# A change to a kernel

A Trainium2 kernel in raw Bass. Each change is traced through the code before it is run; then its result is given, and at the end why.

## The inputs

From the reference program:

~~~python
kernel_name = 'mk_seq_postln_d1_jaxref_r8_0e9e3f'
~~~

The reference program's inputs, by name, type and shape:

~~~text
L0_attn_x: float32 [4, 1024, 256]
L0_attn_Wq: float32 [256, 2048]
L0_attn_Wk: float32 [256, 512]
L0_attn_Wv: float32 [256, 512]
L0_attn_Wo: float32 [2048, 256]
L0_ffn_gate_w: float32 [8, 256]
L0_ffn_w_up: float32 [704, 256]
L0_ffn_w_gate: float32 [704, 256]
L0_ffn_w_down: float32 [256, 704]
L0_ffn_up_A: float32 [8, 16, 256]
L0_ffn_up_B: float32 [8, 704, 16]
L0_ffn_gate_A: float32 [8, 16, 256]
L0_ffn_gate_B: float32 [8, 704, 16]
L0_ffn_down_A: float32 [8, 16, 704]
L0_ffn_down_B: float32 [8, 256, 16]
~~~

## The kernel

This version passes the check below. Parts that the changes do not touch are left out, as marked.

~~~python
from contextlib import ExitStack
import concourse.bass as bass
from concourse import mybir
F32 = mybir.dt.float32
F32R = mybir.dt.float32r
BF16 = mybir.dt.bfloat16
ALU = mybir.AluOpType
ACT = mybir.ActivationFunctionType
AX = mybir.AxisListType
P = 128
D = 256
DC = D // P
B, T = 4, 1024
HEADS, KV, HD, WIN = 16, 4, 128, 64
GT2 = 512
TT2 = GT2 // P
REP = HEADS // KV
GT = 256
GW = GT // WIN
NG = B * T // GT
TT = GT // P
NT = B * T // P
E, R, HID = 8, 16, 704
HC = -(-HID // P)
HPAD = HC * P
# ... lines 26 to 36 left out
HI, LO = 0, 1
# ... lines 38 to 40 left out
def need(eng, sem, count):
    if isinstance(count, int) and count <= 0:
        return
    eng.wait_ge(sem, count)
# ... lines 45 to 50 left out
def product(eng, out, stationary, moving, chunks, start=True, stop=True):
    last = None
    n = len(chunks) * len(PARTS)
    for k, c in enumerate(chunks):
        for j, (a, b) in enumerate(PARTS):
# ... lines 56 to 67 stand in the diff
    for k in range(2):
        for t in range(TT2):
            last = pe.matmul(banks[k][:, t * P:(t + 1) * P], mask_wide[:, k, t, :], ident_bf[:, :],
                             start=True, stop=True)
    return last
def expert_weights(raw, split_area, up_b, gate_b):
    w = Named()
    w.raw = carve(raw, FFN_SHAPES)
    raw_up, raw_gt, raw_up_a, raw_gt_a, raw_up_b, raw_gt_b, raw_down_a, raw_down_b, raw_down = w.raw
# ... lines 77 to 89 left out
    w.up_a, w.gate_a = parts(DC, ER), parts(DC, ER)
    w.down_a = parts(HC, ER)
    w.down_b = parts(D)
    w.up_b, w.gate_b = up_b, gate_b
# ... lines 94 to 112 left out
def select(dve, keep, step, k, first_tile, end_tile):
    tiles = slice(first_tile, end_tile)
    count = end_tile - first_tile
    top, chosen, mask_tok = keep.top, keep.chosen, keep.mask_tok
# ... lines 117 to 128 left out
    routed(dve.tensor_reduce(top[:, k, tiles], every, AX.X, ALU.max))
    routed(dve.tensor_tensor(eq, every, wide(top[:, k, tiles]), ALU.is_equal))
    routed(dve.tensor_tensor(eq, eq, orders, ALU.mult))
    routed(dve.tensor_reduce(key, eq, AX.X, ALU.max))
    routed(dve.tensor_tensor(chosen[:, k, tiles, :], eq, wide(key), ALU.is_equal))
    if k == 1:
# ... lines 135 to 141 stand in the diff
        def local(name, shape, dt=F32):
            return ctx.enter_context(nc.sbuf_tensor("attn_" + name, shape, dt))
        raw_wq = [carve(raw[:, g * RQ:], [(DC, REP * HD)])[0] for g in range(KV)]
        raw_wo = [carve(raw[:, g * RQ:], [(REP, D)])[0] for g in range(KV)]
        raw_wk, raw_wv = carve(raw[:, KV * RQ:], [(DC, KV * HD), (DC, KV * HD)])
        n_q, n_k = 2 * DC * HEADS * HD, 2 * DC * KV * HD
        wq_sb, wk_sb, wv_sb = (split_area[:, a:b].rearrange("p (a c n) -> p a c n", a=2, c=DC)
# ... lines 149 to 155 stand in the diff
        v_sb = local("v_sb", [P, GW, 2, KV * HD], F32R)
# ... lines 157 to 164 left out
        x1t_first = keep.turned[:, :, :].rearrange("p a (c n) -> p a c n", c=DC)
        o_sb = local("o_sb", [P, 2, 2, TT, REP, P], F32R)
        summed = local("summed", [P, TT, D])
        stats = local("stats", [P, TT, 6])
        mean_var = local("mean_var", [P, TT, 2])
        var_eps = local("var_eps", [P, TT])
        minus_half = keep.minus_half
        rstd = local("rstd", [P, TT])
        x1_cur = keep.x1_cur
        x1t = local("x1t", [P, DC, GT])
        mask = local("mask", [P, P])
        mask_first = local("mask_first", [P, P])
        mask_table = local("mask_table", [P, NG, WIN])
        logits, order = keep.logits, keep.order
        qp = keep.banks[0:2]
        sp = keep.banks[2:4]
        po = keep.banks[4:6]
        yp = keep.banks[6]
        mp = keep.banks[7]
        x_loaded, res_loaded = sem("x_loaded"), sem("res_loaded")
        wk_loaded, wv_loaded, gate_loaded = sem("wk_loaded"), sem("wv_loaded"), sem("gate_loaded")
        x1_stored = keep.x1_stored
# ... lines 187 to 189 left out
        w_hi, w_lo = sem("w_hi"), sem("w_lo")
# ... lines 191 to 197 stand in the diff
                                                  sem("v_carried"), sem("v_ready"))
# ... lines 199 to 205 left out
        x1t_done, x1t_copied, logit_done, logit_copied = (
            sem("x1t_done"), sem("x1t_copied"), sem("logit_done"), sem("logit_copied"))
        mask_set = sem("mask_set")
        consts_ready = sem("consts_ready")
# ... lines 210 to 228 stand in the diff
                wo_rows = wo.rearrange("(h p) n -> p h n", p=P)
                for g in range(KV):
                    sp_.dma_start(raw_wq[g], wq_rows[:, :, g * REP * HD:(g + 1) * REP * HD]).then_inc(wq_loaded[g], 16)
                    if g == 0:
                        sp_.dma_start(raw_wv, wv.rearrange("(c p) n -> p c n", p=P)).then_inc(wv_loaded, 16)
                sp_.dma_start(gate_sb[:, :, :], gate_wt.rearrange("(c p) n -> p c n", p=P)).then_inc(gate_loaded, 16)
                load_x(1)
                for g in range(KV):
                    sp_.wait_ge(w_lo, AT_WQ[g])
                    sp_.dma_start(raw_wo[g], wo_rows[:, g * REP:(g + 1) * REP, :]).then_inc(wo_loaded[g], 16)
                load_x(2)
                load_res(0)
                sp_.wait_ge(w_lo, AT_WO[-1])
                for out, src in ffn_loads:
                    sp_.dma_start(out, src).then_inc(ffn_loaded, 16)
                with sp_.Fori(1, NG - 2) as i:
# ... lines 245 to 256 stand in the diff
                def then_wait(instruction, count):
                    instruction.then_inc(filled, 1)
                    pool.wait_ge(filled, count)
                then_wait(pool.memset(ident[:, :], 0.0), 1)
                pool.affine_select(out=ident[:, :], in_=ident[:, :], compare_op=ALU.not_equal, fill=1.0,
# ... lines 262 to 297 left out
                pool.tensor_copy(keep.ident_bf[:, :], ident[:, :]).then_inc(consts_ready, 1)
# ... lines 299 to 302 left out
                def rstd_of(i):
                    pool.wait_ge(var_ready, i + 1)
                    need(pool, x1_ready, i)
                    pool.tensor_tensor(rstd[:, :], var_eps[:, :], minus_half[:, 0:TT], ALU.pow).then_inc(rstd_ready, 1)
                rstd_of(0)
                with pool.Fori(1, NG - 1) as i:
# ... lines 309 to 311 left out
                for k in range(2):
                    src = mask_tok[:, k, 0:TT2, :].rearrange("p t e -> p (t e)")
                    pool.tensor_copy(experts.first_mask_wide[:, k, :, :].rearrange("p t (e r) -> p (t e) r", r=R),
                                     src.unsqueeze(2).to_broadcast([P, TT2 * E, R])).then_inc(keep.mask_wide_ready, 1)
# ... lines 316 to 329 stand in the diff
                        pe.wait_ge(xt_lo, i + 1)
                    if isinstance(i, int) and i == 0:
                        pe.wait_ge(w_lo, AT_WQ[g])
                    for b in range(2):
                        need(pe, q_copied, 2 * s + b - 1)
# ... lines 335 to 346 left out
                def project_k(i):
                    if isinstance(i, int) and i == 0:
                        pe.wait_ge(xt_lo, 1)
                        pe.wait_ge(w_lo, AT_WK)
                    for b in range(2):
                        if not (isinstance(i, int) and i == 0):
                            pe.wait_ge(q_copied, 8 * i + b + 1)
# ... lines 354 to 358 left out
                def project_v(i):
                    for t in range(TT):
                        if isinstance(i, int) and i == 0:
                            pe.wait_ge(w_lo, AT_WV)
                            pe.wait_ge(q_copied, t + 1)
                        else:
                            pe.wait_ge(q_copied, 8 * i + 2 + t + 1)
                        product(pe, qp[t][:, :], lambda a, c: xt[:, a, c, t * P:(t + 1) * P],
                                lambda a, c: wv_sb[:, a, c, :], range(DC)).then_inc(v_done, 1)
                def scores(i, g):
                    s = 4 * i + g
                    for b in range(2):
                        need(pe, max_done, 2 * s + b - 1)
                        pe.wait_ge(q_copied, 2 * s + 2)
# ... lines 373 to 376 left out
                        for t in range(4):
                            w, pair = 2 * b + t // 2, t % 2
# ... lines 379 to 401 left out
                def project_out(i, g):
# ... lines 403 to 408 left out
                    for t in range(TT):
                        for h in range(REP):
                            last = product(pe, yp[:, t * D:(t + 1) * D],
                                           lambda a, c: o_sb[:, g % 2, a, t, h, :],
                                           lambda a, c: wo_sb[:, a, REP * g + h, :], (0,),
                                           start=(g == 0 and t == 0 and h == 0), stop=(g == KV - 1 and h == REP - 1))
# ... lines 415 to 420 stand in the diff
                                                x1_cur[:, t, c * P:(c + 1) * P], ident[:, :])
                    last.then_inc(x1t_done, 1)
                def gate_logits(i):
                    pe.wait_ge(x1t_copied, i + 1)
                    for t in range(TT):
                        for c in range(DC):
                            last = pe.matmul(mp[:, t * E:(t + 1) * E], x1t[:, c, t * P:(t + 1) * P],
                                             gate_sb[:, c, :], start=(c == 0), stop=(c == DC - 1))
                    last.then_inc(logit_done, 1)
                def group(i, first, last):
                    for g in range(KV):
                        transpose_prob(i, g)
                        if not (last and g == 3):
                            scores(i + (g + 1) // KV, (g + 1) % KV)
# ... lines 435 to 446 stand in the diff
                            if not last:
                                project_v(i + 1)
                            if not first:
                                gate_logits(i - 1)
# ... lines 451 to 457 stand in the diff
                project_v(0)
                project_q(0, 1)
                group(0, True, False)
                pe.wait_ge(gate_loaded, 16)
# ... lines 462 to 480 stand in the diff
            def _(act):
                def split_hi(out, raw):
                    act.activation(out, raw, ACT.Copy).then_inc(w_hi, 1)
                def split_experts(weights):
                    for out, src in weights:
                        act.activation(out(HI), src, ACT.Copy).then_inc(e_hi, 1)
                def prob_hi(i, g):
                    s = 4 * i + g
                    for b in range(2):
                        act.wait_ge(pt_done, 2 * s + b + 1)
                        need(act, o_done, 2 * s + b - 1)
                        act.activation(pt_sb[:, HI, 2 * b:2 * b + 2, :].rearrange("p w n -> p (w n)"),
                                       po[b][:, :], ACT.Copy).then_inc(pt_hi, 1)
# ... lines 494 to 506 left out
                def copy_q(i, g, b):
# ... lines 508 to 510 left out
                    act.activation(q_sb[:, :, 2 * b:2 * b + 2, :].rearrange("p w h q -> p h w q"),
                                   qp[b][:, :].rearrange("p (h w q) -> p h w q", h=2, w=GW),
                                   ACT.Copy).then_inc(q_copied, 1)
                def out_hi(i, g):
                    s = 4 * i + g
                    for b in range(2):
                        act.wait_ge(o_done, 2 * s + b + 1)
                        need(act, wo_done, s - 1)
                        act.activation(o_sb[:, g % 2, HI, b, :, :].rearrange("p h (w q) -> p w h q", w=2),
# ... lines 520 to 528 stand in the diff
                        act.wait_ge(k_done, 2 * i + b + 1)
                        act.activation(kt[:, 2 * b:2 * b + 2, WIN:], qp[b][:, :].rearrange("p (g n) -> p g n", g=2),
                                       ACT.Copy).then_inc(k_copied, 1)
                def v_hi_of(i):
                    need(act, v_carried, i)
                    need(act, o_done, 8 * i)
                    for t in range(TT):
                        act.wait_ge(v_done, 2 * i + t + 1)
# ... lines 537 to 542 stand in the diff
                    for g in range(KV):
                        prob_hi(i, g)
                        if last and g == KV - 1:
                            act.wait_ge(q_done, 8 * NG)
                            split_experts(experts.split_up)
# ... lines 548 to 564 left out
                        if nearly and g in (1, 3):
                            if g == 1:
                                act.wait_ge(ffn_loaded, 16 * len(ffn_loads))
                            split_experts(experts.split_b[g // 2])
                        if last and g < 2:
                            if g == 0:
                                act.wait_ge(k_done, 2 * NG)
                                act.wait_ge(v_done, 2 * NG)
# ... lines 573 to 597 left out
                with act.Fori(1, NG - 2) as i:
                    group(i, False, False)
# ... lines 600 to 608 stand in the diff
            @block.vector
            def _(dve):
                def lo_part(out, src, hi):
                    return dve.tensor_tensor(out, src, hi.bitcast(F32), ALU.subtract)
                def stand(n):
                    dve.memset(spare[:, n:n + 1], 0.0)
                def prob_lo(i, g):
                    s = 4 * i + g
                    for b in range(2):
                        dve.wait_ge(pt_hi, 2 * s + b + 1)
                        lo_part(pt_sb[:, LO, 2 * b:2 * b + 2, :].rearrange("p w n -> p (w n)"), po[b][:, :],
                                pt_sb[:, HI, 2 * b:2 * b + 2, :].rearrange("p w n -> p (w n)")).then_inc(pt_lo, 1)
# ... lines 621 to 644 left out
                def out_lo(i, g):
                    s = 4 * i + g
                    for b in range(2):
                        dve.wait_ge(o_hi, 2 * s + b + 1)
                        lo_part(o_sb[:, g % 2, LO, b, :, :].rearrange("p h (w q) -> p w h q", w=2),
                                po[b][:, :].rearrange("p (w h q) -> p w h q", w=2, h=REP),
# ... lines 651 to 658 stand in the diff
                    dve.tensor_copy(mask_first[:, 0:WIN], mask_table[:, i, :] if isinstance(i, int) else
                                    mask_table[:, bass.ds(i, 1), :].rearrange("p a k -> p (a k)")).then_inc(mask_set, 1)
                def carry_k(i):
                    dve.wait_ge(s_done, 8 * i)
                    dve.tensor_copy(kt[:, :, 0:WIN], kt[:, :, GT:]).then_inc(k_carried, 1)
# ... lines 664 to 666 left out
                def v_lo_of(i):
                    for t in range(TT):
                        dve.wait_ge(v_hi, 2 * i + t + 1)
                        lo_part(v_sb[:, 2 * t + 1, LO, :], qp[t][:, :], v_sb[:, 2 * t + 1, HI, :]).then_inc(v_lo, 1)
# ... lines 671 to 699 left out
                def copy_logits(i):
                    dve.wait_ge(logit_done, i + 1)
                    dve.tensor_copy(logits[:, bass.ds(i * (TT * E), TT * E)], mp[:, 0:TT * E]).then_inc(logit_copied, 1)
# ... lines 703 to 746 left out
                def split_experts(weights):
                    for out, src in weights:
                        splits_seen[0] += 1
                        dve.wait_ge(e_hi, splits_seen[0])
                        lo_part(out(LO), src, out(HI)).then_inc(e_lo, 1)
                def split_lo(out, raw, hi, n):
                    dve.wait_ge(w_hi, n)
                    lo_part(out, raw, hi).then_inc(w_lo, 1)
# ... lines 755 to 770 left out
                with dve.Fori(1, NG - 2) as i:
                    group(i, False, False)
                dve.wait_ge(order_ready, E)
                group(NG - 2, False, False)
# ... lines 775 to 787 stand in the diff
    with ExitStack() as ctx:
        def local(name, shape, dt=F32):
            return ctx.enter_context(nc.sbuf_tensor("ffn_" + name, shape, dt))
        up_sb, gt_sb, down_sb = experts.up, experts.gate, experts.down
# ... lines 792 to 798 stand in the diff
        z_first = local("z_first", [P, 2, 2, 2, GT2], F32R)
        z_delta = local("z_delta", [P, 2, 2, 2, GT2], F32R)
        mask_rows = local("mask_rows", [P, 2, 2, GT2])
        mask_delta = local("mask_delta", [P, GT2])
        parts = local("parts", [P, 2, 3, 2, GT2], F32R)
        y_masked = local("y_masked", [P, 2, GT2])
        y_parts = local("y_parts", [P, 2, GT2], F32R)
        summed = local("summed", [P, TT2, D])
# ... lines 807 to 819 left out
        banks = keep.banks
        pair = [(banks[2], banks[3]), (banks[0], banks[1])]
        z_bank = pair[1][1]
        yb = banks[4:6]
        ob = banks[6:8]
# ... lines 825 to 827 left out
        max_turned, max_spread, exp_done, sum_spread = (
# ... lines 829 to 835 stand in the diff
        z_done = keep.z_done
# ... lines 837 to 844 left out
        out_read, stats_done, mean_done, var_ready, rstd_ready, norm_done = (
# ... lines 846 to 851 stand in the diff
        def sums(j):
            if j == HC - 1:
                return pair[j % 2][0][HLAST:P, :], pair[j % 2][0][0:HLAST, :]
            return pair[j % 2][0][:, :], pair[j % 2][1][:, :]
        def lo_place(j, k):
            if j == HC - 1:
                return parts[HLAST:P, j % 2, k, HI, :]
            return parts[:, j % 2, k, LO, :]
# ... lines 860 to 876 left out
            group(NG2 - 1, 1)
# ... lines 878 to 886 stand in the diff
                def store(n, first=0, end=TT2):
# ... lines 888 to 897 stand in the diff
                store(NG2 - 2)
                for half in range(2):
                    store(NG2 - 1, HALF * half, HALF * (half + 1))
                sp_.wait_ge(out_stored, 16 * (NG2 + 1))
            @block.gpsimd
            def _(pool):
# ... lines 904 to 920 left out
                def second_mask(n, p):
                    pool.wait_ge(mask_copied, 2 * n + 2)
# ... lines 923 to 952 left out
                for half in range(2):
# ... lines 954 to 962 stand in the diff
                def turn_weights(n, banks):
                    pe.wait_ge(c_wide_ready, 2 * n + 2)
                    for k in range(2):
                        for t in range(TT2):
                            last = pe.transpose(banks[k][:, t * P:(t + 1) * P], c_wide[:, k, t, :], ident[:, :])
                    last.then_inc(c_done, 1)
                def low_rank_in(n, p, k):
                    if k == 1:
                        pe.wait_ge(z_masked, 4 * n + 2)
                    pe.wait_ge(x1t_lo, 2 * n + 2)
                    w = (up_a_sb, gt_a_sb)[k]
                    product(pe, z_bank[:, :], lambda a, c: w[:, a, c, :],
                            lambda a, c: x1t[p][:, a, c, :], range(DC)).then_inc(z_done, 1)
# ... lines 976 to 982 stand in the diff
                    if j == HC - 1:
                        product(pe, pair[j % 2][0][:, :], lambda a, c: up_sb[:, a, c, cols],
                                lambda a, c: x1t[p][:, a, c, :], range(DC), stop=False)
                    for k, (w, wb) in enumerate(((up_sb, up_b_sb), (gt_sb, gt_b_sb))):
                        bank_ = pair[j % 2][0 if j == HC - 1 else k]
# ... lines 988 to 1000 left out
                        if j == 0 and k == 0 and isinstance(n, int) and n == 0:
                            pe.wait_ge(soft, 1)
                            pe.transpose(ob[0][0:2 * B, 0:P], tile_max[:, :], ident[:, :]).then_inc(max_turned, 1)
# ... lines 1004 to 1027 left out
                def down(n, j):
                    u = HC * n + j
                    if j == 0:
                        need(pe, out_read, TT2 * n - HALF)
                        if isinstance(n, int) and n == 0:
                            pe.wait_ge(c_copied, 2)
# ... lines 1034 to 1052 left out
                def group(n, p):
                    first = isinstance(n, int) and n == 0
                    last = n_is_last(n)
                    for j in range(HC):
# ... lines 1057 to 1070 stand in the diff
                            before = (n, j - 1) if j > 0 else (n - 1, HC - 1)
                            down_low_rank(*before)
# ... lines 1073 to 1077 left out
                        if j == 0 and first:
                            pe.wait_ge(soft, 5)
                            pe.matmul(ob[1][:, 0:2 * B], ones[:, :], tile_sum[:, :], start=True, stop=True).then_inc(sum_spread, 1)
# ... lines 1081 to 1088 left out
                fold(NG2 - 1)
            @block.scalar
# ... lines 1091 to 1098 stand in the diff
                    act.activation(mask_rows[:, p, 0, :], banks[0][:, :], ACT.Copy).then_inc(mask_copied, 1)
                    need(act, z_masked, 4 * n)
                    need(act, second_ready, n)
                    act.activation(mask_delta[:, :], banks[1][:, :], ACT.Copy).then_inc(mask_copied, 1)
                def copy_weights(n, p, banks):
                    act.wait_ge(c_done, n + 1)
                    for k in range(2):
                        act.activation(c_rows[:, 2 * p + k, :], banks[k][:, :], ACT.Copy).then_inc(c_copied, 1)
                def z_hi_of(n, p, which, k):
                    act.wait_ge(z_masked, 4 * n + 2 * k + which + 1)
                    act.activation((z_first, z_delta)[which][:, p, k, HI, :], product_z[:, 2 * k + which, :], ACT.Copy).then_inc(z_hi, 1)
# ... lines 1110 to 1119 left out
                def part_hi_of(n, j, k):
# ... lines 1121 to 1127 left out
                    act.activation(parts[rows, j % 2, k, HI, :], gated[rows, k, :] if k < 2 else mixed_sb[rows, 0, :],
                                   ACT.Copy).then_inc(part_hi, 1)
                def y_hi_of(n):
                    act.wait_ge(y_summed, n + 1)
                    need(act, fold_done, TT2 * n)
                    act.activation(y_parts[:, HI, :], y_masked[:, 0, :], ACT.Copy).then_inc(y_hi, 1)
# ... lines 1134 to 1163 left out
                act.activation(down_sb[:, HI, :, :], experts.raw_down, ACT.Copy).then_inc(down_hi, 1)
                act.wait_ge(soft, 4)
                act.activation(top[:, :, :], top[:, :, :], ACT.Exp).then_inc(exp_done, 1)
# ... lines 1167 to 1169 left out
            def _(dve):
                def lo_part(out_, src, hi):
                    return dve.tensor_tensor(out_, src, hi.bitcast(F32), ALU.subtract)
# ... lines 1173 to 1179 stand in the diff
                        need(dve, z_gate_delta_lo, n)
                        need(dve, z_up_delta_lo, n)
                    for which in range(2):
                        m = mask_rows[:, p, 0, :] if which == 0 else mask_delta[:, :]
                        bank = pair[0][1] if k == 1 and isinstance(n, int) and n == 0 else z_bank
                        dve.tensor_tensor(product_z[:, 2 * k + which, :], bank[:, :], m, ALU.mult).then_inc(z_masked, 1)
                def z_lo_of(n, p, which, k):
# ... lines 1187 to 1189 left out
                    lo_part(both[:, LO, :], product_z[:, 2 * k + which, :], both[:, HI, :]).then_inc(done, 1)
# ... lines 1191 to 1195 left out
                def scale(n, p, j, k):
                    u = HC * n + j
                    dve.wait_ge(gate_done, 2 * u + k + 1)
                    if j == 0:
                        dve.wait_ge(c_copied, 2 * n + 2)
# ... lines 1201 to 1210 left out
                def part_lo_of(n, j, k):
# ... lines 1212 to 1214 left out
                    lo_part(lo_place(j, k), gated[rows, k, :] if k < 2 else mixed_sb[rows, 0, :],
                            parts[rows, j % 2, k, HI, :]).then_inc(part_lo, 1)
# ... lines 1217 to 1221 left out
                def y_lo_of(n):
                    dve.wait_ge(y_hi, n + 1)
                    lo_part(y_parts[:, LO, :], y_masked[:, 0, :], y_parts[:, HI, :]).then_inc(y_lo, 1)
# ... lines 1225 to 1256 left out
                def first_weights():
                    dve.wait_ge(sum_spread, 1)
                    softmax_step(dve.reciprocal(seq_inv[:, :], ob[1][:, 0:2 * B]))
                    dve.tensor_tensor(weight[:, :, :].rearrange("p k (b t) -> p (k b) t", t=TPB), by_seq,
                                      seq_inv[:, :].unsqueeze(2).to_broadcast([P, 2 * B, TPB]), ALU.mult).then_inc(weight_ready, 1)
# ... lines 1262 to 1265 left out
                def group(n, p):
                    first = isinstance(n, int) and n == 0
                    last = isinstance(n, int) and n == NG2 - 1
                    for j in range(HC):
                        gate(n, j, 0)
                        if first and j == 0:
                            dve.wait_ge(down_hi, 1)
                            lo_part(down_sb[:, LO, :, :], experts.raw_down, down_sb[:, HI, :, :]).then_inc(down_lo, 1)
# ... lines 1274 to 1304 left out
                dve.wait_ge(mask_copied, 2)
# ... lines 1306 to 1326 left out
                for half in range(2):
                    add_out(NG2 - 1, HALF * half, HALF * (half + 1))
# ... lines 1329 to 1336 stand in the diff
        def sbuf(name, shape, dt=F32):
            return ctx.enter_context(nc.sbuf_tensor(name, shape, dt))
        keep = Named()
# ... lines 1340 to 1346 stand in the diff
        keep.order, keep.key = sbuf("order", [P, E]), sbuf("key", [P, NT])
# ... lines 1348 to 1356 stand in the diff
        experts = expert_weights(raw, split_area, sbuf("up_b_sb", [P, 2, HPAD], F32R), sbuf("gt_b_sb", [P, 2, HPAD], F32R))
        def by_rows(w):
            return w.rearrange("(c p) n -> p c n", p=P)
        r_up, r_gate, r_up_a, r_gate_a, r_up_b, r_gate_b, r_down_a, r_down_b, r_down = experts.raw
        ffn_loads = [
            (r_up, by_rows(w_up)), (r_gate, by_rows(w_gate)), (r_up_a, by_rows(up_a)), (r_gate_a, by_rows(gate_a)),
            (r_up_b[:, 0, :], up_b), (r_gate_b[:, 0, :], gate_b), (r_down_b[:, 0, :], down_b),
        ]
# ... lines 1365 to 1372 stand in the diff
    from concourse.bass_utils import run_bass_kernel_spmd
    def put(name):
        return np.asarray(inputs[name])
# ... lines 1376 to 1382 stand in the diff
        "up_a": put("L0_ffn_up_A").reshape(ER, D).T, "up_b": rows_first(put("L0_ffn_up_B")),
        "gate_a": put("L0_ffn_gate_A").reshape(ER, D).T, "gate_b": rows_first(put("L0_ffn_gate_B")),
        "down_a": put("L0_ffn_down_A").reshape(ER, HID).T, "down_b": rows_first(put("L0_ffn_down_B")),
# ... lines 1386 to 1388 left out
    args = [nc.dram_tensor(name, a.shape, F32, kind="ExternalInput").ap() for name, a in arrays.items()]
    out = nc.dram_tensor("out", [B * T, D], F32, kind="ExternalOutput").ap()
# ... lines 1391 to 1393 left out
~~~

## The check

Each version is built for the chip and then run in the instruction-level simulator with its race detector on. The run must end, and the outputs must be finite and agree with the reference within bounds. A version can fail by a data race, a semaphore race, a deadlock, NaN or inf, wrong values, a read of memory that it has not written, or a refusal by the build. The simulator fills memory that was never written with NaN and refuses most reads of bytes that still belong to an earlier tile.

## Change 1, to the kernel above

~~~diff
--- before.py
+++ after.py
@@ -56,12 +56,6 @@
             m = k * len(PARTS) + j
             last = eng.matmul(out, stationary(a, c), moving(b, c), start=start and m == 0,
                               stop=stop and m == n - 1, skip_group_check=True)
-    return last
-def turn_tiles(pe, banks, tokens, ident):
-    last = None
-    for c in range(DC):
-        for t in range(TT2):
-            last = pe.transpose(banks[c][:, t * P:(t + 1) * P], tokens[:, t, c * P:(c + 1) * P], ident[:, :])
     return last
 def turn_mask_tiles(pe, banks, mask_wide, ident_bf):
     last = None
@@ -135,7 +129,7 @@
         dve.tensor_scalar(mask_tok[:, 0, tiles, :], chosen[:, 0, tiles, :], 2.0, None, ALU.mult)
         routed(dve.tensor_tensor(eq, chosen[:, 1, tiles, :], chosen[:, 0, tiles, :], ALU.subtract))
         routed(dve.tensor_scalar(mask_tok[:, 1, tiles, :], eq, 2.0, None, ALU.mult))
-def attention_phase(nc, sem, raw, split_area, experts, x, wq, wk, wv, wo, gate_wt, ffn_loads, x1_dram, keep):
+def attention_phase(nc, sem, raw, split_area, experts, x, x_t, wq, wk, wv, wo, gate_wt, ffn_loads, x1_dram, x1t_dram, keep):
     ident, ffn_loaded = keep.ident, keep.ffn_loaded
     top, mask_tok = keep.top, keep.mask_tok
     with ExitStack() as ctx:
@@ -149,7 +143,7 @@
                                for a, b in ((0, n_q), (n_q, n_q + n_k), (n_q + n_k, n_q + 2 * n_k)))
         wo_sb = local("wo_sb", [P, 2, HEADS, D], F32R)
         gate_sb = local("gate_sb", [P, DC, E])
-        x_in = local("x_in", [P, TT, D])
+        xt_raw = local("xt_raw", [P, DC, GT])
         x_res = local("x_res", [P, TT, D])
         xt = local("xt", [P, 2, DC, GT], F32R)
         kt = local("kt", [P, KV, WIN + GT])
@@ -191,7 +185,7 @@
         ident_ready, masks_ready, filled = sem("ident_ready"), sem("masks_ready"), sem("filled")
         carry_zero = sem("carry_zero")
         half_ready = sem("half_ready")
-        xt_done, xt_hi, xt_lo = sem("xt_done"), sem("xt_hi"), sem("xt_lo")
+        xt_hi, xt_lo = sem("xt_hi"), sem("xt_lo")
         q_done, q_copied = sem("q_done"), sem("q_copied")
         k_done, k_copied, k_carried = sem("k_done"), sem("k_copied"), sem("k_carried")
         v_done, v_hi, v_lo, v_carried, v_ready = (sem("v_done"), sem("v_hi"), sem("v_lo"),
@@ -210,19 +204,24 @@
         route, order_ready = keep.route, keep.order_ready
         e_hi, e_lo = sem("e_hi"), sem("e_lo")
         x_tiles = x.rearrange("(n t p) d -> n p t d", t=TT, p=P)
+        xt_tiles = x_t.rearrange("(c p) (n t) -> n p c t", p=P, t=GT)
         x1_tiles = x1_dram.rearrange("(n t p) d -> n p t d", t=TT, p=P)
+        x1t_tiles = x1t_dram.rearrange("(c p) (n t) -> n p c t", p=P, t=GT)
         with nc.Block() as block:
             @block.sync
             def _(sp_):
                 def load_x(i):
-                    need(sp_, xt_done, i)
-                    sp_.dma_start(x_in[:, :, :], x_tiles[i]).then_inc(x_loaded, 16)
+                    need(sp_, xt_lo, i)
+                    sp_.dma_start(xt_raw[:, :, :], xt_tiles[i]).then_inc(x_loaded, 16)
                 def load_res(i):
                     need(sp_, y_read, i)
                     sp_.dma_start(x_res[:, :, :], x_tiles[i]).then_inc(res_loaded, 16)
                 def store_x1(i):
                     sp_.wait_ge(x1_ready, i + 1)
                     sp_.dma_start(x1_tiles[i], x1_cur[:, :, :]).then_inc(x1_stored, 16)
+                def store_x1t(i):
+                    sp_.wait_ge(x1t_copied, i + 1)
+                    sp_.dma_start(x1t_tiles[i], x1t[:, :, :]).then_inc(keep.x1t_stored, 16)
                 load_x(0)
                 sp_.dma_start(raw_wk, wk.rearrange("(c p) n -> p c n", p=P)).then_inc(wk_loaded, 16)
                 wq_rows = wq.rearrange("(c p) n -> p c n", p=P)
@@ -245,12 +244,16 @@
                     load_x(i + 2)
                     load_res(i)
                     store_x1(i - 1)
+                    store_x1t(i - 1)
                 for i in (NG - 2, NG - 1):
                     load_res(i)
                     store_x1(i - 1)
-                sp_.dma_start(keep.x1_in[:, :, :], x1_dram.rearrange("(n t p) d -> n p t d", t=TT2, p=P)[0])\
-                    .then_inc(keep.x1_loaded, 16)
+                    store_x1t(i - 1)
+                sp_.wait_ge(keep.x1t_stored, 16 * (NG - 1))
+                sp_.dma_start(keep.x1t_in[:, :, :], x1t_dram.rearrange("(c p) (n t) -> n p c t", p=P, t=GT2)[0])\
+                    .then_inc(keep.x1t_loaded, 16)
                 store_x1(NG - 1)
+                store_x1t(NG - 1)
                 sp_.wait_ge(ffn_loaded, 16 * len(ffn_loads))
             @block.gpsimd
             def _(pool):
@@ -316,14 +319,6 @@
                 rstd_of(NG - 1)
             @block.tensor
             def _(pe):
-                def transpose_x(i):
-                    pe.wait_ge(x_loaded, 16 * (i + 1))
-                    need(pe, logit_copied, i - 2)
-                    for c in range(DC):
-                        for t in range(TT):
-                            last = pe.transpose(mp[:, (c * TT + t) * P:(c * TT + t + 1) * P],
-                                                x_in[:, t, c * P:(c + 1) * P], ident[:, :])
-                    last.then_inc(xt_done, 1)
                 def project_q(i, g):
                     s = 4 * i + g
                     if g == 0:
@@ -415,6 +410,7 @@
                     last.then_inc(wo_done, 1)
                 def transpose_x1(i):
                     pe.wait_ge(x1_ready, i + 1)
+                    need(pe, logit_copied, i)
                     for c in range(DC):
                         for t in range(TT):
                             last = pe.transpose(mp[:, (c * TT + t) * P:(c * TT + t + 1) * P],
@@ -435,12 +431,9 @@
                         if not (last and g >= 2):
                             project_q(i + (g + 2) // KV, (g + 2) % KV)
                         head_out(i, g)
-                        if g == 1 and not last:
-                            transpose_x(i + 1)
                         if g == 2:
                             if not last:
                                 project_k(i + 1)
-                                pe.wait_ge(xt_lo, i + 2)
                             if not first:
                                 transpose_x1(i - 1)
                         if g == 3:
@@ -451,7 +444,6 @@
                         if not (first and g == 0):
                             project_out(i - (g == 0), (g - 1) % KV)
                 pe.wait_ge(ident_ready, 1)
-                transpose_x(0)
                 project_k(0)
                 project_q(0, 0)
                 scores(0, 0)
@@ -462,19 +454,16 @@
                 with pe.Fori(1, NG - 1) as i:
                     group(i, False, False)
                 group(NG - 1, False, True)
-                pe.wait_ge(keep.x1_loaded, 16)
-                pe.wait_ge(q_copied, 8 * NG)
-                turn_tiles(pe, qp, keep.x1_in, ident).then_inc(keep.x1t_done, 1)
                 project_out(NG - 1, KV - 1)
                 pe.wait_ge(keep.x1t_lo, 2)
                 pe.wait_ge(e_lo, 2)
+                pe.wait_ge(q_copied, 8 * NG)
                 pe.wait_ge(max_done, 8 * NG)
                 for bank, w in ((qp[1], experts.up_a), (sp[1], experts.gate_a)):
                     product(pe, bank[:, :], lambda a, c: w[:, a, c, :],
                             lambda a, c: x1t_first[:, a, c, :], range(DC)).then_inc(keep.z_done, 1)
                 pe.wait_ge(keep.mask_wide_ready, 2)
                 turn_mask_tiles(pe, (qp[0], po[1]), experts.first_mask_wide, keep.ident_bf).then_inc(keep.mask_done, 1)
-                pe.wait_ge(logit_copied, NG - 1)
                 transpose_x1(NG - 1)
                 gate_logits(NG - 1)
             @block.scalar
@@ -520,9 +509,9 @@
                                        po[b][:, :].rearrange("p (w h q) -> p w h q", w=2, h=REP),
                                        ACT.Copy).then_inc(o_hi, 1)
                 def xt_hi_of(i):
-                    act.wait_ge(xt_done, i + 1)
+                    act.wait_ge(x_loaded, 16 * (i + 1))
                     need(act, q_done, 8 * i)
-                    act.activation(xt[:, HI, :, :].rearrange("p c n -> p (c n)"), mp[:, :], ACT.Copy).then_inc(xt_hi, 1)
+                    act.activation(xt[:, HI, :, :], xt_raw[:, :, :], ACT.Copy).then_inc(xt_hi, 1)
                 def copy_k(i):
                     need(act, k_carried, i)
                     for b in range(2):
@@ -537,6 +526,7 @@
                         act.activation(v_sb[:, 2 * t + 1, HI, :], qp[t][:, :], ACT.Copy).then_inc(v_hi, 1)
                 def copy_x1t(i):
                     act.wait_ge(x1t_done, i + 1)
+                    need(act, keep.x1t_stored, 16 * i)
                     act.activation(x1t[:, :, :].rearrange("p c n -> p (c n)"), mp[:, :], ACT.Copy).then_inc(x1t_copied, 1)
                 def group(i, first, last):
                     nearly = isinstance(i, int) and i == NG - 2
@@ -600,9 +590,9 @@
                 group(NG - 2, False, False)
                 group(NG - 1, False, True)
                 act.wait_ge(o_done, 8 * NG)
-                act.wait_ge(keep.x1t_done, 1)
+                act.wait_ge(keep.x1t_loaded, 16)
                 for c in range(DC):
-                    act.activation(x1t_first[:, HI, c, :], qp[c][:, :], ACT.Copy).then_inc(keep.x1t_hi, 1)
+                    act.activation(x1t_first[:, HI, c, :], keep.x1t_in[:, c, :], ACT.Copy).then_inc(keep.x1t_hi, 1)
                 split_experts(experts.split_last)
                 split_experts(experts.split_gate)
                 copy_x1t(NG - 1)
@@ -651,8 +641,7 @@
                                 o_sb[:, g % 2, HI, b, :, :].rearrange("p h (w q) -> p w h q", w=2)).then_inc(o_lo, 1)
                 def xt_lo_of(i):
                     dve.wait_ge(xt_hi, i + 1)
-                    lo_part(xt[:, LO, :, :].rearrange("p c n -> p (c n)"), mp[:, :],
-                            xt[:, HI, :, :].rearrange("p c n -> p (c n)")).then_inc(xt_lo, 1)
+                    lo_part(xt[:, LO, :, :], xt_raw[:, :, :], xt[:, HI, :, :]).then_inc(xt_lo, 1)
                 def set_mask(i):
                     dve.wait_ge(masks_ready, 1)
                     need(dve, max_done, 8 * i)
@@ -775,13 +764,13 @@
                 group(NG - 1, False, True)
                 for c in range(DC):
                     dve.wait_ge(keep.x1t_hi, c + 1)
-                    lo_part(x1t_first[:, LO, c, :], qp[c][:, :], x1t_first[:, HI, c, :]).then_inc(keep.x1t_lo, 1)
+                    lo_part(x1t_first[:, LO, c, :], keep.x1t_in[:, c, :], x1t_first[:, HI, c, :]).then_inc(keep.x1t_lo, 1)
                 norm_stats(NG - 1)
                 norm_apply(NG - 1)
                 split_experts(experts.split_last)
                 split_experts(experts.split_gate)
                 copy_logits(NG - 1)
-def expert_phase(nc, sem, raw, experts, x1_dram, out, keep):
+def expert_phase(nc, sem, raw, experts, x1_dram, x1t_dram, out, keep):
     NG2 = B * T // GT2
     TPB = T // P
     HALF = TT2 // 2
@@ -792,7 +781,7 @@
         up_a_sb, gt_a_sb, down_a_sb = experts.up_a, experts.gate_a, experts.down_a
         up_b_sb, gt_b_sb, down_b_sb = experts.up_b, experts.gate_b, experts.down_b
         [product_z, c_rows, gated, mixed_sb] = carve(raw, [(4, GT2), (4, GT2), (2, GT2), (1, GT2)])
-        ident, x1_in, x1_loaded, top, mask_tok = keep.ident, keep.x1_in, keep.x1_loaded, keep.top, keep.mask_tok
+        ident, x1t_in, x1t_loaded, top, mask_tok = keep.ident, keep.x1t_in, keep.x1t_loaded, keep.top, keep.mask_tok
         minus_half, ident_bf, ones = keep.minus_half, keep.ident_bf, keep.ones
         x1_res = local("x1_res", [P, TT2, D])
         x1t = [keep.turned[:, :, :].rearrange("p a (c n) -> p a c n", c=DC), local("x1t", [P, 2, DC, GT2], F32R)]
@@ -829,7 +818,7 @@
             sem("max_turned"), sem("max_spread"), sem("exp_done2"), sem("sum_spread"))
         weight_ready = sem("weight_ready")
         mask_wide_ready, c_wide_ready = keep.mask_wide_ready, sem("c_wide_ready")
-        x1t_done, x1t_hi, x1t_lo = keep.x1t_done, keep.x1t_hi, keep.x1t_lo
+        x1t_hi, x1t_lo = keep.x1t_hi, keep.x1t_lo
         mask_done = keep.mask_done
         mask_copied, second_ready = sem("mask_copied"), sem("second_ready")
         c_done, c_copied = sem("c_done"), sem("c_copied")
@@ -846,6 +835,7 @@
             sem("out_read"), sem("stats_done2"), sem("mean_done2"), sem("var_ready2"), sem("rstd_ready2"),
             sem("norm_done"))
         x1_tiles = x1_dram.rearrange("(n t p) d -> n p t d", t=TT2, p=P)
+        x1t_tiles = x1t_dram.rearrange("(c p) (n t) -> n p c t", p=P, t=GT2)
         out_tiles = out.rearrange("(n t p) d -> n p t d", t=TT2, p=P)
         def rows_of(j):
             return slice(0, HLAST if j == HC - 1 else P)
@@ -878,9 +868,9 @@
         with nc.Block() as block:
             @block.sync
             def _(sp_):
-                def load_x1(n):
-                    need(sp_, x1t_done, n)
-                    sp_.dma_start(x1_in[:, :, :], x1_tiles[n]).then_inc(x1_loaded, 16)
+                def load_x1t(n):
+                    need(sp_, x1t_lo, 2 * n)
+                    sp_.dma_start(x1t_in[:, :, :], x1t_tiles[n]).then_inc(x1t_loaded, 16)
                 def load_res(n):
                     need(sp_, out_read, TT2 * n)
                     sp_.dma_start(x1_res[:, :, :], x1_tiles[n]).then_inc(res_loaded, 16)
@@ -888,10 +878,11 @@
                     sp_.wait_ge(norm_done, TT2 * n + end)
                     sp_.dma_start(out_tiles[n][:, first:end, :], summed[:, first:end, :]).then_inc(out_stored, 16)
                 sp_.wait_ge(keep.x1_stored, 16 * NG)
-                load_x1(1)
+                sp_.wait_ge(keep.x1t_stored, 16 * NG)
+                load_x1t(1)
                 load_res(0)
                 with sp_.Fori(1, NG2 - 1) as n:
-                    load_x1(n + 1)
+                    load_x1t(n + 1)
                     load_res(n)
                     store(n - 1)
                 load_res(NG2 - 1)
@@ -954,9 +945,6 @@
                     rstd_of(NG2 - 1, HALF * half, HALF * (half + 1))
             @block.tensor
             def _(pe):
-                def turn_x1(n):
-                    pe.wait_ge(x1_loaded, 16 * (n + 1))
-                    turn_tiles(pe, pair[1], x1_in, ident).then_inc(x1t_done, 1)
                 def turn_masks(n):
                     pe.wait_ge(mask_wide_ready, 2 * n + 2)
                     turn_mask_tiles(pe, pair[0], mask_wide, ident_bf).then_inc(mask_done, 1)
@@ -976,7 +964,7 @@
                 def base(n, p, j):
                     u = HC * n + j
                     need(pe, gate_done, 2 * u - 2)
-                    slot = {2: mask_copied, 3: x1t_lo, 4: c_copied}.get(j)
+                    slot = {2: mask_copied, 4: c_copied}.get(j)
                     if slot:
                         pe.wait_ge(slot, 2 * n + 2 if n_is_last(n) else 2 * n + 4)
                     cols = slice(j * P, (j + 1) * P)
@@ -1057,14 +1045,12 @@
                         u = HC * n + j
                         base(n, p, j)
                         if not last:
-                            if j > 0:
+                            if j in (1, 3, HC - 2):
                                 pe.wait_ge(gate_done, 2 * u)
                             if j == 3:
                                 turn_weights(n + 1, pair[0])
                             elif j == 1:
                                 turn_masks(n + 1)
-                            elif j == 2:
-                                turn_x1(n + 1)
                             elif j == HC - 2:
                                 low_rank_in(n + 1, 1 - p, 0)
                         if j > 0 or not first:
@@ -1091,8 +1077,8 @@
             def _(act):
                 def turned_hi(n, p):
                     for c in range(DC):
-                        act.wait_ge(x1t_done, n + 1)
-                        act.activation(x1t[p][:, HI, c, :], pair[1][c][:, :], ACT.Copy).then_inc(x1t_hi, 1)
+                        act.wait_ge(x1t_loaded, 16 * (n + 1))
+                        act.activation(x1t[p][:, HI, c, :], x1t_in[:, c, :], ACT.Copy).then_inc(x1t_hi, 1)
                 def copy_masks(n, p, banks=pair[0]):
                     act.wait_ge(mask_done, n + 1)
                     need(act, y_read, 2 * n - 2)
@@ -1173,7 +1159,7 @@
                 def turned_lo(n, p):
                     for c in range(DC):
                         dve.wait_ge(x1t_hi, 2 * n + c + 1)
-                        lo_part(x1t[p][:, LO, c, :], pair[1][c][:, :], x1t[p][:, HI, c, :]).then_inc(x1t_lo, 1)
+                        lo_part(x1t[p][:, LO, c, :], x1t_in[:, c, :], x1t[p][:, HI, c, :]).then_inc(x1t_lo, 1)
                 def mask_z(n, p, k):
                     dve.wait_ge(z_done, 2 * n + k + 1)
                     if k == 0:
@@ -1329,8 +1315,9 @@
                     norm_stats(NG2 - 1, HALF * half, HALF * (half + 1))
                 for half in range(2):
                     norm_apply(NG2 - 1, HALF * half, HALF * (half + 1))
-def build(nc, x, wq, wk, wv, wo, gate_wt, w_up, w_gate, w_down, up_a, up_b, gate_a, gate_b, down_a, down_b, out):
+def build(nc, x, x_t, wq, wk, wv, wo, gate_wt, w_up, w_gate, w_down, up_a, up_b, gate_a, gate_b, down_a, down_b, out):
     x1_dram = nc.dram_tensor("x1_dram", [B * T, D], F32, kind="Internal").ap()
+    x1t_dram = nc.dram_tensor("x1t_dram", [D, B * T], F32, kind="Internal").ap()
     with ExitStack() as ctx:
         def sem(name):
             return ctx.enter_context(nc.semaphore(name))
@@ -1340,7 +1327,7 @@
         keep.ident, keep.ident_bf, keep.ones = sbuf("ident", [P, P]), sbuf("ident_bf", [P, P], BF16), sbuf("ones", [P, P])
         keep.minus_half = sbuf("minus_half", [P, TT2])
         keep.x1_cur = sbuf("x1_cur", [P, TT, D])
-        keep.x1_in = sbuf("x1_in", [P, TT2, D])
+        keep.x1t_in = sbuf("x1t_in", [P, DC, GT2])
         keep.turned = sbuf("turned", [P, 2, DC * GT2], F32R)
         keep.logits, keep.same = sbuf("logits", [P, NT * E]), sbuf("same", [P, NT, E])
         keep.chosen = sbuf("chosen", [P, 2, NT, E])
@@ -1348,9 +1335,10 @@
         keep.top = sbuf("top", [P, 2, NT])
         keep.mask_tok = sbuf("mask_tok", [P, 2, NT, E], BF16)
         keep.banks = [ctx.enter_context(nc.psum_tensor(f"bank{k}", [P, 512], F32)) for k in range(8)]
-        keep.ffn_loaded, keep.x1_loaded, keep.x1_stored = sem("ffn_loaded"), sem("x1_loaded2"), sem("x1_stored")
+        keep.ffn_loaded, keep.x1t_loaded = sem("ffn_loaded"), sem("x1t_loaded")
+        keep.x1_stored, keep.x1t_stored = sem("x1_stored"), sem("x1t_stored")
         keep.route, keep.order_ready = sem("route"), sem("order_ready")
-        keep.x1t_done, keep.x1t_hi, keep.x1t_lo = sem("x1t_done2"), sem("x1t_hi"), sem("x1t_lo")
+        keep.x1t_hi, keep.x1t_lo = sem("x1t_hi"), sem("x1t_lo")
         keep.z_done, keep.mask_wide_ready, keep.mask_done = sem("z_done"), sem("mask_wide_ready"), sem("mask_done")
         raw = sbuf("raw", [P, RAW])
         split_area = sbuf("split_area", [P, 2 * DC * (HEADS + 2 * KV) * HD], F32R)
@@ -1365,8 +1353,8 @@
         for r_, w_ in ((r_down_a, down_a), (r_down, w_down)):
             ffn_loads += [(r_[:, 0:HC - 1, :], by_rows(w_[0:WHOLE, :])), (r_[0:HLAST, HC - 1, :], w_[WHOLE:, :]),
                           (r_[HLAST:P, HC - 1, :], w_[WHOLE:, :])]
-        attention_phase(nc, sem, raw, split_area, experts, x, wq, wk, wv, wo, gate_wt, ffn_loads, x1_dram, keep)
-        expert_phase(nc, sem, raw, experts, x1_dram, out, keep)
+        attention_phase(nc, sem, raw, split_area, experts, x, x_t, wq, wk, wv, wo, gate_wt, ffn_loads, x1_dram, x1t_dram, keep)
+        expert_phase(nc, sem, raw, experts, x1_dram, x1t_dram, out, keep)
 def kernel(**inputs):
     import numpy as np
     import concourse.bacc as bacc
@@ -1376,7 +1364,7 @@
     def rows_first(a):
         return a.transpose(0, 2, 1).reshape(ER, a.shape[1])
     arrays = {
-        "x": put("L0_attn_x").reshape(B * T, D),
+        "x": put("L0_attn_x").reshape(B * T, D), "x_t": put("L0_attn_x").reshape(B * T, D).T,
         "wq": put("L0_attn_Wq"), "wk": put("L0_attn_Wk"), "wv": put("L0_attn_Wv"), "wo": put("L0_attn_Wo"),
         "gate_wt": put("L0_ffn_gate_w").T,
         "w_up": put("L0_ffn_w_up").T, "w_gate": put("L0_ffn_w_gate").T, "w_down": put("L0_ffn_w_down").T,
~~~

### Trace

1. Hunks in order.
- `turn_tiles` is deleted; `attention_phase` gains `x_t` and `x1t_dram`.
- `x_in` becomes `xt_raw` [P,2,256]; `xt_done` is dropped.
- SP: `load_x` waits on `xt_lo`; `store_x1t` is new; the first expert load reads `x1t_dram` into `x1t_in`.
- PE: `transpose_x` and its calls go, with a `xt_lo` wait; `transpose_x1` gains a `logit_copied` wait; the tail loses the turn and moves `q_copied`.
- ACT/DVE: `xt` comes from `xt_raw`, `x1t_first` from `x1t_in`; `copy_x1t` waits on `x1t_stored`.
- Expert phase: `turn_x1` goes, slot 3 of `base` goes, the `gate_done` wait is limited to j in (1,3,4).
- `build` and `kernel` add the DRAM tensor, semaphores and transposed input.

2. Shapes and space. `xt_raw` holds 2*256*4 = 2048 bytes, as `x_in` held 2*256*4. `x1t_in` holds 2*512*4 = 4096, as `x1_in` held 4*256*4. There is no SBUF growth. `x_t` is [256,4096]; `"(c p) (n t) -> n p c t"` with t=256 gives [16,128,2,256], which matches `xt_raw` and `x1t`; t=512 gives [8,128,2,512], which matches `x1t_in`. Inner runs are contiguous. This closes.

3. Can `xt_raw` be overwritten while read, or loads share the semaphore in flight? `need(sp_, xt_lo, i)` precedes load i. `xt_lo` = i needs `xt_hi` = i, which needs `x_loaded` = 16*i. For load 1: `xt_lo` 1, so both the ACT and DVE reads of load 0 are finished. In the loop i=1 loads 3 after `xt_lo` 3; i=13 loads 15. One DMA is in flight at a time.

4. Does the later release of `load_x` stall SP? Load 2 needs `xt_lo` 2, so ACT's `xt_hi_of(1)` needs `q_done` 8, which `project_q(0,3)` gives at g=1 of group 0. The wo loads that `project_out(0,0)` needs are queued before load 2. `load_res(0)` follows it and serves the norm in group 1. For trip i, `xt_lo` i+2 is made in group i, while `load_res(i)` serves group i+1. The ACT positions are left out, but no printed dependency makes a cycle.

5. Bank `mp` after removing `transpose_x`. `transpose_x1(i)` writes all 512 columns; `gate_logits(i)` writes 16 after `x1t_copied` i+1. The new `need(pe, logit_copied, i)` means every earlier logit was copied. In group 1 the count is 0; in the tail it is 15, the former explicit wait. Before the last group, the removed `transpose_x(i+1)` waited for the same i-1 count earlier in the same group, so no new cycle appears there. It also proves that `gate_logits(i-1)` finished reading `x1t` before `copy_x1t(i)`.

6. `x1t` against its store. `need(act, keep.x1t_stored, 16 * i)` holds copy i until stores 0..i-1 landed, and store i waits on `x1t_copied` i+1. So stores are one at a time and the counter is unambiguous. The first expert load waits 16*15 after stores 0..14 were issued, covering tokens 0..511.

7. Phase tail on PE. `qp[1]` is written after `q_copied` 128 and `x1t_lo` 2. `x1t_lo` needs `x1t_loaded`, which needs store 14, which needs `transpose_x1(14)` in group 15 at g=2; all precede it on PE. No deadlock.

8. Who completes store 15? SP issues `store_x1t(NG - 1)` and then only `wait_ge(ffn_loaded, ...)`, long since reached. The attention block can therefore end while this DMA still reads its source. For `store_x1` the source is `keep.x1_cur`, which outlives the phase. For `store_x1t` the source is `x1t = local("x1t", [P, DC, GT])`, entered in the attention `ExitStack` and freed with it. Does a wait precede reuse of those bytes? Only SP's `wait_ge(keep.x1t_stored, 16 * NG)` in the expert block. PE, ACT, DVE and Pool do not wait on it. The Trainium skill's DMA page says only the full completion count tells that a DMA is done, so the end of the issuing stream proves nothing.

9. Which expert buffers lie there? Printed attention sizes ahead of `x1t`: `wo_sb` 32768, `gate_sb` 64, `xt_raw` 2048, `x_res` 2048, `xt` 4096, `kt` 5120, `v_sb` 16384, `o_sb` 16384, `summed` 2048, about 81000, plus lines left out that hold `q_sb`, `neg_s` and probabilities, by use at least 12 KiB. That puts `x1t` near 95000 to 100000 or somewhat higher. Expert: `x1_res` 4096, `x1t` 8192, `z_first` 16384, `z_delta` 16384, `mask_rows` 8192, `mask_delta` 2048, `parts` 24576, `y_masked` 4096, `y_parts` 4096, `summed` 4096, about 92000, plus left-out wide masks of about 6 KiB and then small softmax and statistics buffers. The freed 2 KiB plausibly lies at `summed` or at those small buffers. `summed` would be ordered through `res_loaded`; softmax scratch written at the start of the phase would not. The exact offsets are not printed.

10. Expert turns. `load_x1t(n)` waits `x1t_lo` 2n, so `x1t_in` is free. `low_rank_in(n+1)` at j=4 still waits `gate_done` 2u, which frees `z_bank`, and its own `x1t_lo` wait replaces slot 3. `turned_hi(n+1)` loses its PE ordering against `base(n-1)` reads of the same `x1t` half; ACT's place inside group n is left out, and ACT's silu work there would follow PE in order. This stays likely safe.

11. Forecast. Arithmetic and waits inside each phase close. The exposed access is the last `x1t` store, whose source is freed while no compute engine waits for it; an early expert write there would be unordered. Whether such a buffer lies on those bytes is likely, not certain. A data race is the leading forecast.

Verdict before the run: it fails with a data race (chance of passing: 42 in 100).

### Result

The version failed with a data race.

~~~text
RaceCondition: Single-core race (core 0)
WRITE(ffn_mask_wide) without proper synchronization with prior op READ(attn_x1t) that updates x1t_stored to 256, but this WRITE only waited on x1t_stored >= 240. The prior op is SDMA packets on HWDGE queue of SP (qSPDynamicHW) engines 0,1,2,3,4,5,6,7,8,9,10,11,12,13,14,15 (#88 on engine 0).
Prior Instruction I-139 :  SP DMACopy wait:S[x1t_copied]>=16 out=[dt.float32@x1t_dram_set+3840:[[4096, 128], [524288, 2], [1, 256]]] in=[dt.float32@attn_x1t_set:[[512, 128], [256, 2], [1, 256]]] queue=qSPDynamicHW mode=Copy oob_is_err=True cce_op=AluOpType.bypass single_packet=False ant_dge_precooked=True  update:S[x1t_stored]+=16
Current Instruction I-3146 :  PL TensorCopy out=[dt.bfloat16@ffn_mask_wide_set+512:[[1024, 128], [1, 512]]] in=[dt.bfloat16@mask_tok_set+288:[[512, 128], [1, 32], [0, 16]]]  update:S[mask_wide_ready]++1
~~~

## Trying a fix

Step 8 found this fault: I-139 is `store_x1t(NG - 1)`, still reading `attn_x1t` until `x1t_stored` is 256, while Pool's I-3146 writes `ffn_mask_wide` knowing only 240. A wait for 256 must end SP's attention stream, ahead of every reuse.

~~~diff
--- before.py
+++ after.py
@@ -255,4 +255,5 @@
                 store_x1(NG - 1)
                 store_x1t(NG - 1)
+                sp_.wait_ge(keep.x1t_stored, 16 * NG)
                 sp_.wait_ge(ffn_loaded, 16 * len(ffn_loads))
             @block.gpsimd
~~~

Sixteen stores of 16 give 256, and the new wait follows the last, so SP cannot leave the attention block before the source is read. Pool's known 240 suggests that the block's end passes SP's waits on. No engine needs a later SP instruction to make `x1t_copied` 16, so no cycle appears, and no space is added. The remaining risk is a hidden race in the expert phase, where `turned_hi` lost its wait on PE; its left-out place likely orders it. Chance of passing: 85 in 100.

The patched version passed the check.

The run confirms that the added wait orders the last `x1t` store before the reuse in the simulator; the patched version was not run on a chip. The patch cures the fault. It gives up the overlap of that store with the move into the expert phase, and makes the `16 * NG` wait there redundant.

"must end SP's attention stream" is too strong: the same wait on another engine of that block would serve. Pool's known 240 is weak evidence about the block's end. DVE waits on `x1t_hi`, which follows SP's wait for 240, before `norm_stats(NG - 1)`, so the count may also have reached Pool inside the block through `var_ready`. That the block's end orders Pool after SP's wait is borne out by the passing run. On `turned_hi` the forecast guessed at left-out lines.

## Why change 1 failed

The deciding rule, that freed bytes still need ordering, comes from the message. The Trainium skill's DMA page says data is known to have landed only at the full semaphore count, so on a chip too Pool could overwrite the source and tokens 3840 to 4095 of `x1t_dram` could be wrong (not run).

Before the change no DMA read `x1t`, and the source of `store_x1`, `keep.x1_cur`, outlives the phase.

The trace in hindsight. The forecast was right. Step 8 decided it: freed source, wait on SP only. Step 9 rested on left-out sizes and guessed `summed` or softmax scratch; the message names `ffn_mask_wide`, which that step counted only among "left-out wide masks". Step 6's count for stores 0 to 14 matches the message.

Step 5 holds: the removed `transpose_x(i+1)` had `need(pe, logit_copied, i - 2)`, which called with i+1 gives i-1, the count that `transpose_x1(i-1)` now needs.

The patched version's pass settles step 10's doubt over `turned_hi` in the simulator.

To carry over. When a change adds a DMA that may still run when a phase ends, check whether its source or destination is a phase-local buffer and whether every access to the reused bytes is ordered after the DMA's full count.
